# A change to a kernel

A Trainium2 kernel in raw Bass. Each change is traced through the code before it is run; then its result is given, and at the end why.

## The inputs

From the reference program:

~~~python
kernel_name = 'mk_xattn_ffn_d1_seqx_r8_21a750'
~~~

The reference program's inputs, by name, type and shape:

~~~text
x: float32 [16, 128, 256]
ctx_2048: float32 [16, 128, 256]
L0_xattn_Wq: float32 [256, 256]
L0_xattn_Wk: float32 [64, 256]
L0_xattn_Wv: float32 [64, 256]
L0_xattn_Wfc: float32 [256, 256]
L0_xattn_bfc: float32 [256]
L0_ffn_w_router: float32 [256, 16]
L0_ffn_we1: float32 [16, 256, 128]
L0_ffn_we3: float32 [16, 256, 128]
L0_ffn_we2: float32 [16, 128, 256]
L0_ffn_ws1: float32 [256, 512]
L0_ffn_ws3: float32 [256, 512]
L0_ffn_ws2: float32 [512, 256]
~~~

## The kernel

This version passes the check below.

~~~python
import concourse.bass as bass
from concourse import mybir
from contextlib import ExitStack
P = 128
D = 256
KC = D // P
NB = 16
S = 128
T = NB * S
HD = 8
GROUPS, GH = 8, 4
HEADS = GROUPS * GH
QUADS = 4
HALVES = GROUPS // QUADS
PARTS = 3
GROUP_ROWS = QUADS * HD
ROWS = PARTS * GROUP_ROWS
SCALE = 1.0 / HD ** 0.5
EPS = 1e-5
CH = 512
NC = T // CH
CT = CH // P
E = 16
TOP = 4
SHARED = 4
UNITS = SHARED + E
WU = 3 * D
EARLY = 6
QCOLS = HALVES * GH * S
STACKS = 4
PAIRS = GROUPS // 2
PR = PAIRS
QR = 2
VW = 32
GR = 3
LATE = 3
def build(nc, x, ctxT, WqT, WkT, WvT, WfcT, bfc, wr, W, out):
    f32, f32r, f16, bf16 = mybir.dt.float32, mybir.dt.float32r, mybir.dt.float16, mybir.dt.bfloat16
    ALU, ACT, AX = mybir.AluOpType, mybir.ActivationFunctionType, mybir.AxisListType.X
    q_dram = nc.dram_tensor("q_scratch", [ROWS, HALVES * GH, T], f32, kind="Internal").ap()
    x_t = x.rearrange("(b p) d -> p b d", p=P)
    out_t = out.rearrange("(b p) d -> p b d", p=P)
    ctx_t = ctxT.rearrange("(k p) t -> p k t", p=P)
    def weight_view(w):
        return w.rearrange("(k p) n -> p k n", p=P)
    with ExitStack() as ctx:
        def sb(name, shape, dt, where=ctx):
            return where.enter_context(nc.sbuf_tensor(name, shape, dt))
        def sem(name):
            return ctx.enter_context(nc.semaphore(name))
        ident = sb("ident", [P, P], f32)
        xres = sb("xres", [P, NB, D], f32)
        stats = sb("stats", [P, NB, 6], f32)
        mv = sb("mv", [P, NB, 2], f32)
        rstd = sb("rstd", [P, NB], f32)
        var = sb("var", [P, NB], f32)
        root = sb("root", [P, NB], f32)
        warm = sb("warm", [P, 1], f32)
        shift = sb("shift", [P, NB], f32)
        newton = sb("newton", [P, NB], f32)
        wr_raw = sb("wr_raw", [P, KC, E], f32)
        wr_cut = sb("wr_cut", [P, KC, 2, E], f32r)
        pair = sb("pair", [2 * E, E], f32)
        raw = [sb(f"raw{i}", [P, WU], f32) for i in range(2)]
        Wu = [sb(f"W{u}", [P, 2, WU], f32r) for u in range(EARLY)]
        att = ExitStack()
        with att:
            wq = sb("wq", [P, KC, D], f32, att)
            wk = sb("wk", [P, KC, HALVES * ROWS], f32, att)
            wv = sb("wv", [P, KC, GROUPS * HD], f32, att)
            wfc = sb("wfc", [P, KC, D], f32, att)
            bias = sb("bias", [P, D], f32, att)
            cT = sb("cT", [P, KC, T], f32, att)
            xn = sb("xn", [P, CT, D], f32, att)
            xT = sb("xT", [P, KC, CH], f32, att)
            qhl = [sb(f"qhl{c}", [P, HALVES, 2, CH], f32r, att) for c in range(QR)]
            kst = sb("kst", [P, HALVES, T], f32r, att)
            minus_hi = sb("minus_hi", [P, 1], f32, att)
            in_part = sb("in_part", [P, PARTS, QUADS], f32, att)
            own = sb("own", [P, QUADS], f32, att)
            vres = sb("vres", [P, CT, GROUPS, HD], f32, att)
            V3 = sb("V3", [P, NB, GROUPS, VW], bf16, att)
            qs = [sb(f"qs{i}", [P, QCOLS], f32r, att) for i in range(STACKS)]
            ks = [sb(f"ks{i}", [P, QUADS, HALVES, S], f32r, att) for i in range(STACKS)]
            p32 = [sb(f"p32_{i}", [P, 2 * GH * S], f32, att) for i in range(PR)]
            phi = [sb(f"phi_{i}", [P, 2 * GH * S], f16, att) for i in range(PR)]
            plo = [sb(f"plo_{i}", [P, 2 * GH * S], f16, att) for i in range(PR)]
            mx = [sb(f"mx{i}", [P, QUADS, HALVES, GH], f32, att) for i in range(STACKS)]
            mrow = [sb(f"mrow{i}", [HEADS, P], f32r, att) for i in range(STACKS)]
            rden = sb("rden", [P, HEADS // 2], f32, att)
            osum = sb("osum", [P, HEADS // 2, HD], f32, att)
            O = sb("O", [P, D], f32, att)
            OT = sb("OT", [P, KC, P], f32, att)
        ex = ExitStack()
        with ex:
            Wu += [sb(f"W{u}", [P, 2, WU], f32r, ex) for u in range(EARLY, UNITS - LATE)]
            x2hi = sb("x2hi", [P, KC, T], f32r, ex)
            x2lo = sb("x2lo", [P, KC, T], f32r, ex)
            cwT = sb("cwT", [2 * E, T], f32r, ex)
            sel = sb("sel", [2 * E, E, P], f32r, ex)
            h = [sb(f"h{i}", [P, CH], f32, ex) for i in range(2)]
            ghi = [sb(f"ghi{i}", [P, CH], f32r, ex) for i in range(GR)]
            glo = [sb(f"glo{i}", [P, CH], f32r, ex) for i in range(GR)]
            router = ExitStack()
            with router:
                xn2 = [sb(f"xn2_{i}", [P, CT, D], f32, router) for i in range(2)]
                lg = sb("lg", [P, NB, E], f32, router)
                pr = sb("pr", [P, NB, E], f32, router)
                above = sb("above", [P, NB, E], f32, router)
                tie = sb("tie", [P, NB, E], f32, router)
                rank = [sb("rank", [P, NB, E], f32, router), lg]
                top8 = sb("top8", [P, NB, 8], f32, router)
                cw = sb("cw", [P, NB, 2, E], f32, router)
                one = sb("one", [P, NB, 1], f32, router)
            Wu += [sb(f"W{u}", [P, 2, WU], f32r, ex) for u in range(UNITS - LATE, UNITS)]
        logitsT = [xn2[c // 2][0:2 * E, 2 * (c % 2):2 * (c % 2) + 2, :].rearrange("p t d -> p (t d)") for c in range(NC)]
        ysb = [raw[m][:, 0:CH] for m in range(KC)]
        def banks(shapes):
            with ExitStack() as here:
                return [here.enter_context(nc.psum_tensor(name, shape, f32)) for name, shape in shapes]
        psQ0, psQ1, psT, psK, psV = banks([("psQ0", [P, CH]), ("psQ1", [P, CH]), ("psT", [P, KC, CH]),
                                           ("psK", [ROWS, CH]), ("psV", [P, 2 * CT, GROUPS * HD])])
        psQ = [psQ0, psQ1]
        psST0, psST1, psO, psM, psS0, psS1 = banks([
            ("psST0", [P, 2 * GH * S]), ("psST1", [P, 2 * GH * S]), ("psO", [P, HEADS // 2, VW]), ("psM", [P, 2 * D]),
            ("psS0", [P, GH * S]), ("psS1", [P, GH * S])])
        psS, psST = [psS0, psS1], [psST0, psST1]
        psH0, psH1, psG0, psG1, psC0, psC1, psY0, psY1 = banks([
            (name, [P, CH]) for name in ("psH0", "psH1", "psG0", "psG1", "psC0", "psC1", "psY0", "psY1")])
        psH, psG, psC, psY = [psH0, psH1], [psG0, psG1], [psC0, psC1], [psY0, psY1]
        x2_banks = [psC, psY]
        x_in = [sem(f"x_in{c}") for c in range(NC)]
        ctx_in = [sem(f"ctx_in{c}") for c in range(NC)]
        wq_in, wk_in, wv_in, wfc_in, bias_in, wr_in = (sem(n) for n in (
            "wq_in", "wk_in", "wv_in", "wfc_in", "bias_in", "wr_in"))
        raw_in = [sem(f"raw_in{i}") for i in range(2)]
        ident_zero, ident_made, fill_made = sem("ident_zero"), sem("ident_made"), sem("fill_made")
        ks_zero, ks_ready, ks_made = sem("ks_zero"), sem("ks_ready"), sem("ks_made")
        ks_other_made, own_made = sem("ks_other_made"), sem("own_made")
        part_ones, part_made = sem("part_ones"), sem("part_made")
        dve_steps = sem("dve_steps")
        warm_made, var_made, root_made = sem("warm_made"), sem("var_made"), sem("root_made")
        rstd_made = sem("rstd_made")
        xn_made, xT_psum, xT_made = sem("xn_made"), sem("xT_psum"), sem("xT_made")
        k_psum, v_psum, q_psum = sem("k_psum"), sem("v_psum"), sem("q_psum")
        k_hi_made, k_lo_made, v_made = sem("k_hi_made"), sem("k_lo_made"), sem("v_made")
        q_hi_made, q_lo_made = sem("q_hi_made"), sem("q_lo_made")
        stacked = [sem(f"stacked{c}") for c in range(NC)]
        stack_in = [sem(f"stack_in{i}") for i in range(STACKS)]
        bias_added = sem("bias_added")
        s_psum, max_made, maxT_psum, row_made = sem("s_psum"), sem("max_made"), sem("maxT_psum"), sem("row_made")
        row_in = [sem(f"row_in{i}") for i in range(STACKS)]
        st_psum, phi_made, p32_made, plo_made = sem("st_psum"), sem("phi_made"), sem("p32_made"), sem("plo_made")
        pv_done, o_read, half_made = sem("pv_done"), sem("o_read"), sem("half_made")
        oT_psum, oT_made, fc_done, x1_made = sem("oT_psum"), sem("oT_made"), sem("fc_done"), sem("x1_made")
        w_hi, w_lo, wr_made = sem("w_hi"), sem("w_lo"), sem("wr_made")
        x2_psum, x2_hi_made, x2_lo_made = sem("x2_psum"), sem("x2_hi_made"), sem("x2_lo_made")
        logitsT_psum, logitsT_made = sem("logitsT_psum"), sem("logitsT_made")
        logits, shifted, exps, cw_made = sem("logits"), sem("shifted"), sem("exps"), sem("cw_made")
        cwT_psum, cwT_made, sel_zero, sel_made = sem("cwT_psum"), sem("cwT_made"), sem("sel_zero"), sem("sel_made")
        up_done, gate_done, silu_done, prod_done = sem("up_done"), sem("gate_done"), sem("silu_done"), sem("prod_done")
        ghi_made, glo_made, down_done = sem("ghi_made"), sem("glo_made"), sem("down_done")
        y_made, yT_psum, final, stored = sem("y_made"), sem("yT_psum"), sem("final"), sem("stored")
        class Steps:
            def __init__(self, eng, s):
                self.eng, self.s, self.n = eng, s, 0
            def link(self, ins):
                ins.then_inc(self.s, 1)
                self.n = self.n + 1
                self.eng.wait_ge(self.s, self.n)
        def known(v):
            return isinstance(v, int)
        def wait(eng, s, v):
            if not known(v) or v > 0:
                eng.wait_ge(s, v)
        def batches(eng, body, peeled=1):
            for b in range(peeled):
                body(b, b % STACKS, b // STACKS)
            with eng.Fori(0, (NB - STACKS) // STACKS) as i:
                for u in range(peeled, STACKS + peeled):
                    body(STACKS * i + u, u % STACKS, i + u // STACKS)
            for b in range(NB - STACKS + peeled, NB):
                body(b, b % STACKS, b // STACKS)
        CUTS = ((0, 1), (2, 3), (4, 5), ())
        Q_PART, K_PART = (0, 1, 0), (0, 0, 1)
        def first(b):
            return known(b) and b == 0
        def last(b):
            return known(b) and b == NB - 1
        def slot_after(slot, turn, by):
            return (slot + by) % STACKS, turn + (slot + by) // STACKS
        def exists(b):
            return not known(b) or 0 <= b < NB
        STACKED = 16 * PARTS * HALVES
        def g_slot_used(n, u):
            return n - (GR - 1) if u >= GR else n - (UNITS % GR) + 1 if u < UNITS % GR else n - (UNITS % GR) - GR + 1
        block = ctx.enter_context(nc.Block())
        @block.sync
        def _(sp):
            for c in range(NC):
                cs, bs = slice(c * CH, (c + 1) * CH), slice(c * CT, (c + 1) * CT)
                sp.dma_start(cT[:, :, cs], ctx_t[:, :, cs]).then_inc(ctx_in[c], 16)
                sp.dma_start(xres[:, bs, :], x_t[:, bs, :]).then_inc(x_in[c], 16)
            sp.dma_start(bias[:], bfc.partition_broadcast(P)).then_inc(bias_in, 16)
            sp.dma_start(wfc[:], weight_view(WfcT)).then_inc(wfc_in, 16)
            sp.dma_start(wr_raw[:], weight_view(wr)).then_inc(wr_in, 16)
            def load_stack(b, slot):
                sp.dma_start(qs[slot][0:ROWS, :].bitcast(f32).rearrange("p (g t) -> p g t", t=S),
                             q_dram.rearrange("p g (b t) -> p g b t", t=S)[:, :, bass.ds(b, 1), :]
                             .rearrange("p g b t -> p g (b t)")).then_inc(stack_in[slot], 16)
            def store(c, part):
                for half in range(HALVES):
                    sp.dma_start(q_dram[part * GROUP_ROWS:(part + 1) * GROUP_ROWS, half * GH:(half + 1) * GH,
                                        c * CH:(c + 1) * CH].rearrange("r j t -> j r t"),
                                 qhl[c % QR][:, half, Q_PART[part], :].bitcast(f32)).then_inc(stacked[c], 16)
            def load_row(b, slot):
                sp.wait_ge(row_made, b + 1)
                sp.dma_start(qs[slot][ROWS:ROWS + QUADS, :].bitcast(f32), mrow[slot][:].bitcast(f32))\
                  .then_inc(row_in[slot], 16)
            for c in range(NC):
                if c == NC - 1:
                    sp.wait_ge(fill_made, STACKS)
                    load_row(0, 0)
                sp.wait_ge(q_hi_made, HALVES * (c + 1))
                for part in (0, 2):
                    store(c, part)
                sp.wait_ge(q_lo_made, HALVES * (c + 1))
                store(c, 1)
                if c == 0:
                    sp.wait_ge(stacked[0], STACKED)
                    for b in range(STACKS):
                        load_stack(b, b)
            def sp_batch(b, slot, turn):
                if not first(b):
                    load_row(b, slot)
                if first(b):
                    for c in range(1, NC):
                        sp.wait_ge(stacked[c], STACKED)
                elif exists(b + STACKS - 1):
                    sp.wait_ge(st_psum, PAIRS * b)
                    load_stack(b + STACKS - 1, (slot + STACKS - 1) % STACKS)
            batches(sp, sp_batch)
            for c in range(NC):
                sp.wait_ge(final, 2 * (c + 1))
                sp.dma_start(out_t[:, c * CT:(c + 1) * CT, :], xres[:, c * CT:(c + 1) * CT, :]).then_inc(stored, 16)
            sp.wait_ge(stored, 16 * NC)
        @block.scalar
        def _(act):
            act.dma_start(wk[:], weight_view(WkT)).then_inc(wk_in, 16)
            act.dma_start(wv[:], weight_view(WvT)).then_inc(wv_in, 16)
            act.dma_start(wq[:], weight_view(WqT)).then_inc(wq_in, 16)
            def roots(c, bs):
                act.wait_ge(var_made, c + 1)
                act.activation(root[:, bs], var[:, bs], ACT.Sqrt).then_inc(root_made, 1)
            act.wait_ge(warm_made, 1)
            act.activation(warm[:], warm[:], ACT.Sqrt)
            def high_k(c, half):
                act.wait_ge(k_psum, HALVES * c + half + 1)
                act.activation(kst[0:ROWS, half, c * CH:(c + 1) * CH], psK[:], ACT.Copy).then_inc(k_hi_made, 1)
            def norm_x(c):
                act.wait_ge(rstd_made, c + 1)
                wait(act, xT_psum, c)
                for t in range(CT):
                    b = c * CT + t
                    act.activation(xn[:, t, :], xres[:, b, :], ACT.Identity, bias=shift[:, b:b + 1],
                                   scale=rstd[:, b:b + 1]).then_inc(xn_made, 1)
            def high_w(u):
                act.wait_ge(raw_in[u % 2], 16 * (u // 2 + 1))
                act.activation(Wu[u][:, 0, :], raw[u % 2][:], ACT.Copy).then_inc(w_hi, 1)
            def block_keys(b, slot):
                for quad in range(QUADS - 1, QUADS):
                    ins = act.activation(ks[slot][0:ROWS, quad, :, :], kst[0:ROWS, :, bass.ds(b * S, S)].bitcast(f32),
                                         ACT.Copy, scale=own[0:ROWS, quad:quad + 1])
                ins.then_inc(ks_other_made, 1)
            roots(0, slice(0, CT))
            for c in range(NC):
                high_k(c, 0)
                if c == 0:
                    norm_x(0)
                act.wait_ge(xT_psum, c + 1)
                wait(act, q_psum, 2 * c)
                act.activation(xT[:], psT[:], ACT.Copy).then_inc(xT_made, 1)
                if c + 1 < NC:
                    roots(c + 1, slice((c + 1) * CT, (c + 2) * CT))
                high_k(c, 1)
                if c + 1 < NC:
                    norm_x(c + 1)
                for half in range(HALVES):
                    act.wait_ge(q_psum, 2 * c + half + 1)
                    if half == 0 and c >= QR:
                        act.wait_ge(stacked[c - QR], STACKED)
                    act.activation(qhl[c % QR][:, half, 0, :], psQ[half][:], ACT.Copy).then_inc(q_hi_made, 1)
                for u in CUTS[c]:
                    high_w(u)
                if c == 0:
                    act.wait_ge(own_made, 1)
                    act.wait_ge(k_lo_made, HALVES)
                if c < 2:
                    block_keys(c, c)
            act.wait_ge(k_lo_made, HALVES * NC)
            def act_oT(b):
                act.wait_ge(oT_psum, b + 1)
                act.activation(OT[:].rearrange("p k t -> p (k t)"), psM[:, 0:D], ACT.Copy).then_inc(oT_made, 1)
            def act_batch(b, slot, turn):
                for p in range(PAIRS):
                    n, r = PAIRS * b + p, p
                    if p == 1 and exists(b + 2):
                        block_keys(b + 2, (slot + 2) % STACKS)
                    act.wait_ge(st_psum, n + 1)
                    wait(act, pv_done, n - PR + 1)
                    act.activation(phi[r][:], psST[p % 2][:], ACT.Exp, scale=SCALE).then_inc(phi_made, 1)
                    wait(act, plo_made, n - PR + 1)
                    act.activation(p32[r][:], psST[p % 2][:], ACT.Exp, scale=SCALE).then_inc(p32_made, 1)
                    if p == 3 and exists(b - 1):
                        act_oT(b - 1)
            batches(act, act_batch, peeled=2)
            act_oT(NB - 1)
            roots(NC, slice(0, NB))
            def high_x2(c):
                act.wait_ge(x2_psum, c + 1)
                for k in range(KC):
                    act.activation(x2hi[:, k, c * CH:(c + 1) * CH], x2_banks[c % 2][k][:], ACT.Copy)\
                       .then_inc(x2_hi_made, 1)
            def silu(n, u):
                act.wait_ge(up_done, n + 1)
                wait(act, glo_made, n - 1)
                act.activation(h[u % 2][:], psH[u % 2][:], ACT.Silu).then_inc(silu_done, 1)
            def high_g(n, u):
                act.wait_ge(prod_done, n + 1)
                wait(act, down_done, g_slot_used(n, u))
                act.activation(ghi[u % GR][:], h[u % 2][:], ACT.Copy).then_inc(ghi_made, 1)
            high_x2(0)
            high_x2(1)
            silu(0, 0)
            high_x2(2)
            high_g(0, 0)
            high_x2(3)
            silu(1, 1)
            high_g(1, 1)
            for c in range(NC):
                act.wait_ge(logitsT_psum, c + 1)
                act.activation(logitsT[c], psC[c % 2][0:2 * E, :], ACT.Copy)\
                   .then_inc(logitsT_made, 1)
            act.wait_ge(shifted, 1)
            act.activation(pr[:], lg[:], ACT.Exp).then_inc(exps, 1)
            for u in range(2, SHARED):
                silu(u, u)
                high_g(u, u)
            for c in range(NC):
                act.wait_ge(cwT_psum, c + 1)
                act.activation(cwT[:, c * CH:(c + 1) * CH], psC[c % 2][0:2 * E, :], ACT.Copy).then_inc(cwT_made, 1)
            def act_y(c):
                act.wait_ge(down_done, UNITS * (c + 1))
                for m in range(KC):
                    act.activation(ysb[m], psY[m][:], ACT.Copy).then_inc(y_made, 1)
            def act_chunk(c):
                for u in range(SHARED if first(c) else 0, UNITS):
                    silu(UNITS * c + u, u)
                    high_g(UNITS * c + u, u)
                    if u == 1:
                        act_y(c - 1)
            act_chunk(0)
            with act.Fori(1, NC) as c:
                act_chunk(c)
            act_y(NC - 1)
        @block.gpsimd
        def _(pool):
            pool.memset(ident[:], 0.0).then_inc(ident_zero, 1)
            pool.wait_ge(ident_zero, 1)
            pool.affine_select(out=ident[:], in_=ident[:], compare_op=ALU.not_equal, fill=1.0, base=0,
                               pattern=[[-1, P]], channel_multiplier=1).then_inc(ident_made, 1)
            def load_raw(u):
                wait(pool, w_lo, u - 1)
                pool.dma_start(raw[u % 2][:], W[u]).then_inc(raw_in[u % 2], 16)
            def cut_lo(u):
                pool.wait_ge(w_hi, u + 1)
                pool.tensor_tensor(Wu[u][:, 1, :], raw[u % 2][:], Wu[u][:, 0, :].bitcast(f32), ALU.subtract)\
                    .then_inc(w_lo, 1)
                if u + 2 < UNITS:
                    load_raw(u + 2)
            pool.memset(in_part[:], 1.0).then_inc(part_ones, 1)
            pool.wait_ge(part_ones, 1)
            pool.affine_select(out=in_part[:], in_=in_part[:], compare_op=ALU.is_ge, fill=0.0, base=0,
                               pattern=[[-GROUP_ROWS, PARTS], [-HD, QUADS]], channel_multiplier=1).then_inc(part_ones, 1)
            pool.wait_ge(part_ones, 2)
            pool.affine_select(out=in_part[:], in_=in_part[:], compare_op=ALU.is_ge, fill=0.0, base=HD - 1,
                               pattern=[[GROUP_ROWS, PARTS], [HD, QUADS]], channel_multiplier=-1).then_inc(part_made, 1)
            load_raw(0)
            load_raw(1)
            pool.wait_ge(part_made, 1)
            for slot in range(STACKS):
                rows = ks[slot][ROWS:P, :, :, :].rearrange("p q h t -> p q (h t)")
                pool.memset(ks[slot][ROWS:P, :, :, :].bitcast(f32), 0.0).then_inc(ks_zero, 1)
                pool.memset(qs[slot][ROWS:P, :].bitcast(f32), 0.0).then_inc(fill_made, 1)
                pool.wait_ge(ks_zero, slot + 1)
                pool.wait_ge(fill_made, slot + 1)
                pool.affine_select(out=rows, in_=rows.bitcast(f32), compare_op=ALU.not_equal, fill=-1.0, base=0,
                                   pattern=[[-1, QUADS], [0, HALVES * S]], channel_multiplier=1).then_inc(ks_ready, 1)
                pool.wait_ge(ks_ready, slot + 1)
            pool.wait_ge(bias_in, 16)
            for c in range(NC):
                pool.wait_ge(xn_made, CT * (c + 1))
                here = xres[:, c * CT:(c + 1) * CT, :]
                pool.tensor_tensor(here, here, bias[:].unsqueeze(1).broadcast_to([P, CT, D]), ALU.add)\
                    .then_inc(bias_added, 1)
                for u in CUTS[c]:
                    cut_lo(u)
            def pool_batch(b, slot, turn):
                for p in range(PAIRS):
                    n, r = PAIRS * b + p, p
                    pool.wait_ge(p32_made, n + 1)
                    wait(pool, pv_done, n - PR + 1)
                    pool.tensor_tensor(plo[r][:], p32[r][:], phi[r][:], ALU.subtract).then_inc(plo_made, 1)
            batches(pool, pool_batch)
            pool.wait_ge(x1_made, NB)
            pool.memset(sel[:].bitcast(f32), 0.0).then_inc(sel_zero, 1)
            for part in range(2):
                pool.wait_ge(sel_zero, part + 1)
                pool.affine_select(out=sel[:], in_=sel[:].bitcast(f32), compare_op=ALU.not_equal, fill=1.0,
                                   base=-E * part, pattern=[[-1, E], [0, P]], channel_multiplier=1)\
                    .then_inc(sel_zero if part == 0 else sel_made, 1)
            for u in range(EARLY, UNITS):
                cut_lo(u)
        @block.vector
        def _(dve):
            steps = Steps(dve, dve_steps)
            def variances(bs):
                for b in range(bs.start, bs.stop):
                    ins = dve.bn_aggr(mv[:, b, :], stats[:, b, :])
                steps.link(ins)
                dve.tensor_scalar(var[:, bs], mv[:, bs, 1], EPS, None, ALU.add).then_inc(var_made, 1)
            def make_rstd(times, bs):
                dve.wait_ge(root_made, times)
                steps.link(dve.reciprocal(rstd[:, bs], root[:, bs]))
                steps.link(dve.tensor_tensor(newton[:, bs], rstd[:, bs], rstd[:, bs], ALU.mult))
                steps.link(dve.tensor_tensor(newton[:, bs], newton[:, bs], var[:, bs], ALU.mult))
                steps.link(dve.tensor_scalar(newton[:, bs], newton[:, bs], -0.5, 1.5, ALU.mult, ALU.add))
                steps.link(dve.tensor_tensor(rstd[:, bs], rstd[:, bs], newton[:, bs], ALU.mult))
                dve.scalar_tensor_tensor(shift[:, bs], mv[:, bs, 0], -1.0, rstd[:, bs], ALU.mult, ALU.mult)\
                   .then_inc(rstd_made, 1)
            def cut_hi(u):
                dve.wait_ge(raw_in[u % 2], 16 * (u // 2 + 1))
                dve.tensor_copy(Wu[u][:, 0, :], raw[u % 2][:]).then_inc(w_hi, 1)
            def normed(to, b):
                return dve.tensor_scalar(to, xres[:, b, :], mv[:, b, 0:1], rstd[:, b:b + 1], ALU.subtract, ALU.mult)
            def maximum(b, g, slot):
                dve.wait_ge(s_psum, GROUPS * b + g + 1)
                if g == 0:
                    wait(dve, maxT_psum, b - STACKS + 2)
                dve.tensor_reduce(mx[slot][:, :, g // GH, g % GH], psS[g % 2][:].rearrange("p (q t) -> p q t", q=QUADS),
                                  AX, ALU.max).then_inc(max_made, 1)
            def max_row(b, slot):
                dve.wait_ge(maxT_psum, b + 1)
                dve.tensor_copy(mrow[slot][:], psM[0:HEADS, 0:P]).then_inc(row_made, 1)
            def first_maxima(i):
                for g in (2 * i, 2 * i + 1):
                    maximum(0, g, 0)
            dve.memset(V3[:, :, :, 3 * HD:3 * HD + 1], 1.0)
            dve.memset(warm[:], 1.0).then_inc(warm_made, 1)
            steps.link(dve.memset(minus_hi[:], 0.0))
            dve.memset(minus_hi[2 * GROUP_ROWS:ROWS, :], -1.0)
            def tiles(c):
                return slice(c * CT, (c + 1) * CT)
            def stats_x(c):
                dve.wait_ge(x_in[c], 16)
                for b in range(c * CT, (c + 1) * CT):
                    ins = dve.bn_stats(stats[:, b, :], xres[:, b, :])
                steps.link(ins)
                variances(tiles(c))
            def keys_lo(c, half):
                here = kst[0:ROWS, half, c * CH:(c + 1) * CH]
                dve.wait_ge(k_hi_made, HALVES * c + half + 1)
                dve.scalar_tensor_tensor(here, here.bitcast(f32), minus_hi[0:ROWS, :], psK[:], ALU.mult, ALU.add)\
                   .then_inc(k_lo_made, 1)
            def block_keys(b, slot):
                for quad in range(QUADS - 1):
                    ins = dve.tensor_scalar(ks[slot][0:ROWS, quad, :, :],
                                            kst[0:ROWS, :, bass.ds(b * S, S)].bitcast(f32),
                                            own[0:ROWS, quad:quad + 1], None, ALU.mult)
                ins.then_inc(ks_made, 1)
            def values_cut(c):
                dve.wait_ge(v_psum, c + 1)
                vps = psV[:, 0:CT, :].rearrange("p t (g d) -> p t g d", g=GROUPS)
                part = [V3[:, c * CT:(c + 1) * CT, :, HD * i:HD * (i + 1)] for i in range(3)]
                steps.link(dve.tensor_copy(part[0], vps))
                steps.link(dve.tensor_tensor(vres[:], vps, part[0], ALU.subtract))
                steps.link(dve.tensor_copy(part[1], vres[:]))
                steps.link(dve.tensor_tensor(vres[:], vres[:], part[1], ALU.subtract))
                dve.tensor_copy(part[2], vres[:]).then_inc(v_made, 1)
            def maxima_in(c, i):
                if c == NC - 1:
                    first_maxima(i)
            stats_x(0)
            make_rstd(1, tiles(0))
            dve.wait_ge(part_made, 1)
            dve.tensor_reduce(own[:], in_part[:].rearrange("p s q -> p q s"), AX, ALU.add).then_inc(own_made, 1)
            dve.wait_ge(own_made, 1)
            for c in range(NC):
                keys_lo(c, 0)
                maxima_in(c, 0)
                if c + 1 < NC:
                    stats_x(c + 1)
                values_cut(c)
                if c + 1 < NC:
                    make_rstd(c + 2, tiles(c + 1))
                maxima_in(c, 1)
                keys_lo(c, 1)
                maxima_in(c, 2)
                for half in range(HALVES):
                    dve.wait_ge(q_hi_made, HALVES * c + half + 1)
                    if half == 0 and c >= QR:
                        dve.wait_ge(stacked[c - QR], STACKED)
                    dve.tensor_tensor(qhl[c % QR][:, half, 1, :], psQ[half][:], qhl[c % QR][:, half, 0, :].bitcast(f32),
                                      ALU.subtract).then_inc(q_lo_made, 1)
                    if half == 0:
                        maxima_in(c, 3)
                        if c == NC - 1:
                            max_row(0, 0)
                if c == 0:
                    dve.wait_ge(k_lo_made, HALVES)
                if c < 2:
                    block_keys(c, c)
            def combine(b, half):
                dve.wait_ge(pv_done, PAIRS * b + 2 * half + 2)
                wait(dve, half_made, 2 * b + half)
                dve.reciprocal(rden[:], psO[:, :, 3 * HD])
                dve.tensor_reduce(osum[:], psO[:, :, 0:3 * HD].rearrange("p h (s d) -> p h d s", s=3), AX, ALU.add)\
                   .then_inc(o_read, 1)
                dve.wait_ge(o_read, 2 * b + half + 1)
                if half == 0:
                    wait(dve, oT_psum, b)
                dve.tensor_tensor(O[:, half * P:(half + 1) * P].rearrange("p (h d) -> p h d", d=HD), osum[:],
                                  rden[:].unsqueeze(2).broadcast_to([P, HEADS // 2, HD]), ALU.mult)\
                   .then_inc(half_made, 1)
            def x1_tile(b):
                return xres[:, bass.ds(b, 1), :].rearrange("p b d -> p (b d)")
            def residual(b):
                dve.wait_ge(fc_done, b + 1)
                dve.tensor_tensor(x1_tile(b), psM[:, D:2 * D], x1_tile(b), ALU.add).then_inc(x1_made, 1)
            def x1_stats(b):
                dve.wait_ge(x1_made, b + 1)
                dve.bn_stats(stats[:, bass.ds(b, 1), :].rearrange("p b s -> p (b s)"), x1_tile(b))
            def dve_batch(b, slot, turn):
                one_on, two_on = ((slot + i) % STACKS for i in (1, 2))
                if exists(b - 1):
                    combine(b - 1, 0)
                if exists(b + 1):
                    for g in (4, 5):
                        maximum(b + 1, g, one_on)
                if exists(b - 2):
                    residual(b - 2)
                if exists(b + 2):
                    wait(dve, st_psum, PAIRS * (b - 1))
                    block_keys(b + 2, two_on)
                if exists(b + 1):
                    for g in (6, 7):
                        maximum(b + 1, g, one_on)
                if exists(b - 1):
                    combine(b - 1, 1)
                if exists(b + 1):
                    max_row(b + 1, one_on)
                if exists(b + 2):
                    for g in (0, 1):
                        maximum(b + 2, g, two_on)
                if exists(b - 2):
                    x1_stats(b - 2)
                if exists(b + 2):
                    for g in (2, 3):
                        maximum(b + 2, g, two_on)
            for g in range(4):
                maximum(1, g, 1)
            dve.wait_ge(bias_added, NC)
            batches(dve, dve_batch, peeled=2)
            combine(NB - 1, 0)
            residual(NB - 2)
            combine(NB - 1, 1)
            residual(NB - 1)
            x1_stats(NB - 2)
            x1_stats(NB - 1)
            steps.link(dve.tensor_copy(newton[:], rstd[:]))
            def products(n, u):
                hu = h[u % 2][:]
                dve.wait_ge(silu_done, n + 1)
                dve.wait_ge(gate_done, n + 1)
                if u < SHARED:
                    dve.scalar_tensor_tensor(hu, hu, 1.0 / (TOP + 1), psG[u % 2][:], ALU.mult, ALU.mult)\
                       .then_inc(prod_done, 1)
                else:
                    steps.link(dve.tensor_tensor(hu, hu, psG[u % 2][:], ALU.mult))
                    dve.tensor_tensor(hu, hu, psC[u % 2][:], ALU.mult).then_inc(prod_done, 1)
            def low_g(n, u):
                dve.wait_ge(ghi_made, n + 1)
                wait(dve, down_done, g_slot_used(n, u))
                dve.tensor_tensor(glo[u % GR][:], h[u % 2][:], ghi[u % GR][:].bitcast(f32), ALU.subtract)\
                   .then_inc(glo_made, 1)
            def norm_x2(c):
                wait(dve, x2_psum, c - 1)
                for t in range(CT):
                    normed(xn2[c % 2][:, t, :], c * CT + t).then_inc(xn_made, 1)
            def low_x2(c):
                for k in range(KC):
                    dve.wait_ge(x2_hi_made, KC * c + k + 1)
                    here = slice(c * CH, (c + 1) * CH)
                    dve.tensor_tensor(x2lo[:, k, here], x2_banks[c % 2][k][:], x2hi[:, k, here].bitcast(f32),
                                      ALU.subtract).then_inc(x2_lo_made, 1)
            variances(slice(0, NB))
            make_rstd(NC + 1, slice(0, NB))
            dve.wait_ge(rstd_made, NC + 1)
            norm_x2(0)
            norm_x2(1)
            dve.wait_ge(wr_in, 16)
            steps.link(dve.tensor_copy(wr_cut[:, :, 0, :], wr_raw[:]))
            dve.tensor_tensor(wr_cut[:, :, 1, :], wr_raw[:], wr_cut[:, :, 0, :].bitcast(f32), ALU.subtract)
            dve.tensor_tensor(pair[:], ident[0:2 * E, 0:E], ident[0:2 * E, E:2 * E], ALU.add).then_inc(wr_made, 1)
            low_x2(0)
            norm_x2(2)
            low_x2(1)
            norm_x2(3)
            products(0, 0)
            low_x2(2)
            low_g(0, 0)
            low_x2(3)
            products(1, 1)
            cut_hi(EARLY)
            low_g(1, 1)
            cut_hi(EARLY + 1)
            dve.wait_ge(logits, 1)
            lps = psC[0][:, 0:NB * E].rearrange("p (b e) -> p b e", e=E)
            per_expert = [P, NB, E]
            steps.link(dve.tensor_reduce(one[:, :, 0], lps, AX, ALU.max))
            dve.tensor_tensor(lg[:], lps, one[:].broadcast_to(per_expert), ALU.subtract).then_inc(shifted, 1)
            dve.wait_ge(exps, 1)
            steps.link(dve.tensor_reduce(one[:, :, 0], pr[:], AX, ALU.add))
            steps.link(dve.reciprocal(one[:], one[:]))
            steps.link(dve.tensor_tensor(pr[:], pr[:], one[:].broadcast_to(per_expert), ALU.mult))
            for b in range(NB):
                ins = dve.max(top8[:, b, :], pr[:, b, :])
            steps.link(ins)
            fourth = top8[:, :, TOP - 1:TOP].broadcast_to(per_expert)
            dve.tensor_tensor(above[:], pr[:], fourth, ALU.is_gt)
            steps.link(dve.tensor_tensor(tie[:], pr[:], fourth, ALU.is_equal))
            steps.link(dve.tensor_reduce(one[:, :, 0], above[:], AX, ALU.add))
            products(2, 2)
            src = tie
            for i in range(4):
                dst, step = rank[i % 2], 1 << i
                dve.tensor_copy(dst[:, :, 0:step], src[:, :, 0:step])
                steps.link(dve.tensor_tensor(dst[:, :, step:], src[:, :, step:], src[:, :, 0:E - step], ALU.add))
                src = dst
            low_g(2, 2)
            cut_hi(EARLY + 2)
            steps.link(dve.tensor_tensor(rank[0][:], src[:], one[:].broadcast_to(per_expert), ALU.add))
            steps.link(dve.scalar_tensor_tensor(rank[1][:], rank[0][:], float(TOP), tie[:], ALU.is_le, ALU.mult))
            steps.link(dve.tensor_tensor(rank[0][:], rank[1][:], above[:], ALU.add))
            steps.link(dve.tensor_tensor(lg[:], rank[0][:], pr[:], ALU.mult))
            steps.link(dve.tensor_reduce(one[:, :, 0], lg[:], AX, ALU.add))
            steps.link(dve.reciprocal(one[:], one[:]))
            steps.link(dve.tensor_scalar(one[:], one[:], TOP / (TOP + 1.0), None, ALU.mult))
            steps.link(dve.tensor_tensor(lg[:], lg[:], one[:].broadcast_to(per_expert), ALU.mult))
            steps.link(dve.tensor_copy(cw[:, :, 0, :].bitcast(f32r), lg[:]))
            dve.tensor_tensor(cw[:, :, 1, :].bitcast(f32r), lg[:], cw[:, :, 0, :], ALU.subtract).then_inc(cw_made, 1)
            def add_y(c):
                dve.wait_ge(yT_psum, c + 1)
                for i in range(2):
                    here = xres[:, bass.ds(c * CT + 2 * i, 2), :].rearrange("p b d -> p (b d)")
                    dve.tensor_tensor(here, psC[i][:], here, ALU.add).then_inc(final, 1)
            for u in range(3, UNITS):
                products(u, u)
                low_g(u, u)
                if EARLY + u < UNITS:
                    if EARLY + u >= UNITS - LATE:
                        dve.wait_ge(cwT_psum, NC)
                    cut_hi(EARLY + u)
            base = steps.n
            with dve.Fori(1, NC) as c:
                steps.n = base + E * (c - 1)
                for u in range(UNITS):
                    products(UNITS * c + u, u)
                    low_g(UNITS * c + u, u)
                    if u == 3:
                        add_y(c - 1)
            add_y(NC - 1)
        @block.tensor
        def _(pe):
            mm = pe.matmul
            def scores(b, g, slot, turn):
                if g == 0:
                    pe.wait_ge(stack_in[slot], 16 * (turn + 1))
                    pe.wait_ge(ks_made, b + 1)
                    pe.wait_ge(ks_other_made, b + 1)
                    if known(b) and b == 0:
                        pe.wait_ge(ks_ready, STACKS)
                wait(pe, max_made, GROUPS * b + g - 1)
                mm(psS[g % 2][:], qs[slot][0:ROWS, g * S:(g + 1) * S], ks[slot][0:ROWS, :, g // GH, :],
                   start=True, stop=True).then_inc(s_psum, 1)
            def maxima_T(b, slot):
                pe.wait_ge(max_made, GROUPS * (b + 1))
                pe.transpose(psM[0:HEADS, 0:P], mx[slot][:].rearrange("p q h j -> p (q h j)"), ident[:]).then_inc(maxT_psum, 1)
            def keys(c, half):
                wait(pe, k_lo_made, HALVES * c + half)
                for k in range(KC):
                    ins = mm(psK[:], wk[:, k, half * ROWS:(half + 1) * ROWS], cT[:, k, c * CH:(c + 1) * CH],
                             start=k == 0, stop=k == KC - 1)
                ins.then_inc(k_psum, 1)
            def scores_in(c, i):
                if c == NC - 1:
                    for g in (2 * i, 2 * i + 1):
                        scores(0, g, 0, 0)
            def queries(c, half):
                wait(pe, q_lo_made, HALVES * (c - 1) + half + 1)
                for k in range(KC):
                    ins = mm(psQ[half][:], wq[:, k, half * P:(half + 1) * P], xT[:, k, :],
                             start=k == 0, stop=k == KC - 1)
                ins.then_inc(q_psum, 1)
            def x_turned(c):
                if c == 0:
                    pe.wait_ge(ident_made, 1)
                wait(pe, xT_made, c)
                for t in range(CT):
                    pe.wait_ge(xn_made, c * CT + t + 1)
                    for k in range(KC):
                        ins = pe.transpose(psT[:, k, t * P:(t + 1) * P], xn[:, t, k * P:(k + 1) * P], ident[:])
                ins.then_inc(xT_psum, 1)
            def values_of(c):
                if c == 0:
                    pe.wait_ge(wv_in, 16)
                wait(pe, v_made, c)
                for t in range(CT):
                    for k in range(KC):
                        ins = mm(psV[:, t, :], cT[:, k, (c * CT + t) * P:(c * CT + t + 1) * P], wv[:, k, :],
                                 start=k == 0, stop=k == KC - 1)
                ins.then_inc(v_psum, 1)
            for c in range(NC):
                if c == 0:
                    pe.wait_ge(wk_in, 16)
                pe.wait_ge(ctx_in[c], 16)
                keys(c, 0)
                if c == 0:
                    values_of(c)
                x_turned(c)
                scores_in(c, 0)
                if c > 0:
                    values_of(c)
                scores_in(c, 1)
                keys(c, 1)
                scores_in(c, 2)
                if c == 0:
                    pe.wait_ge(wq_in, 16)
                pe.wait_ge(xT_made, c + 1)
                queries(c, 0)
                scores_in(c, 3)
                queries(c, 1)
            pe.wait_ge(v_made, NC)
            maxima_T(0, 0)
            def scores_T(b, p, slot, turn):
                wait(pe, p32_made, PAIRS * b + p - 1)
                if p == 0:
                    pe.wait_ge(row_in[slot], 16 * (turn + 1))
                for i in range(2):
                    g = 2 * p + i
                    half = g // QUADS
                    ins = mm(psST[p % 2][:, i * GH * S:(i + 1) * GH * S], ks[slot][:, g % QUADS, half, :],
                             qs[slot][:, half * GH * S:(half + 1) * GH * S], start=True, stop=True)
                ins.then_inc(st_psum, 1)
            def values(b, p):
                r = p
                if p % 2 == 0:
                    wait(pe, o_read, 2 * b + p // 2)
                pe.wait_ge(phi_made, PAIRS * b + p + 1)
                pe.wait_ge(plo_made, PAIRS * b + p + 1)
                for i in range(2 * GH):
                    g = 2 * p + i // GH
                    v = V3[:, bass.ds(b, 1), g, 0:3 * HD + 1].rearrange("p b d -> p (b d)")
                    to = psO[:, (p % 2) * 2 * GH + i, 0:3 * HD + 1]
                    mm(to, phi[r][:, i * S:(i + 1) * S], v, start=True, stop=False)
                    ins = mm(to, plo[r][:, i * S:(i + 1) * S], v, start=False, stop=True)
                ins.then_inc(pv_done, 1)
            def transpose_O(b):
                pe.wait_ge(half_made, 2 * (b + 1))
                pe.wait_ge(row_made, min(b + 3, NB) if known(b) else b + 3)
                for k in range(KC):
                    ins = pe.transpose(psM[:, k * P:(k + 1) * P], O[:, k * P:(k + 1) * P], ident[:])
                ins.then_inc(oT_psum, 1)
            def project(b):
                pe.wait_ge(oT_made, b + 1)
                for k in range(KC):
                    ins = mm(psM[:, D:2 * D], OT[:, k, :], wfc[:, k, :], start=k == 0, stop=k == KC - 1)
                ins.then_inc(fc_done, 1)
            def pe_batch(b, slot, turn):
                one_on, two_on = slot_after(slot, turn, 1), slot_after(slot, turn, 2)
                scores_T(b, 0, slot, turn)
                if exists(b - 1):
                    values(b - 1, 1)
                if exists(b - 2):
                    project(b - 2)
                if exists(b + 1):
                    scores(b + 1, 4, *one_on)
                    scores(b + 1, 5, *one_on)
                scores_T(b, 1, slot, turn)
                if exists(b - 1):
                    values(b - 1, 2)
                if exists(b + 1):
                    scores(b + 1, 6, *one_on)
                    scores(b + 1, 7, *one_on)
                scores_T(b, 2, slot, turn)
                if exists(b - 1):
                    values(b - 1, 3)
                if exists(b + 2):
                    scores(b + 2, 0, *two_on)
                if exists(b + 1):
                    maxima_T(b + 1, one_on[0])
                if exists(b + 2):
                    scores(b + 2, 1, *two_on)
                scores_T(b, 3, slot, turn)
                values(b, 0)
                if exists(b - 1):
                    transpose_O(b - 1)
                if exists(b + 2):
                    scores(b + 2, 2, *two_on)
                    scores(b + 2, 3, *two_on)
            for g in range(4):
                scores(1, g, 1, 0)
            pe.wait_ge(xT_made, NC)
            pe.wait_ge(k_lo_made, HALVES * NC)
            pe.wait_ge(q_lo_made, HALVES * NC)
            pe.wait_ge(wfc_in, 16)
            batches(pe, pe_batch, peeled=2)
            project(NB - 2)
            for p in (1, 2, 3):
                values(NB - 1, p)
            transpose_O(NB - 1)
            project(NB - 1)
            def transpose_x2(c):
                wait(pe, x2_lo_made, KC * (c - 1))
                for t in range(CT):
                    pe.wait_ge(xn_made, NB + c * CT + t + 1)
                    for k in range(KC):
                        ins = pe.transpose(x2_banks[c % 2][k][:, t * P:(t + 1) * P],
                                           xn2[c % 2][:, t, k * P:(k + 1) * P], ident[:])
                ins.then_inc(x2_psum, 1)
            def router_logits():
                pe.wait_ge(wr_made, 1)
                pe.wait_ge(x2_lo_made, KC * NC)
                for c in range(NC):
                    wait(pe, logitsT_made, c - 1)
                    i = 0
                    for k in range(KC):
                        for xs in (x2hi, x2lo):
                            ins = mm(psC[c % 2][0:2 * E, :], wr_cut[:, k, :, :].rearrange("p a e -> p (a e)"), xs[:, k, c * CH:(c + 1) * CH],
                                     start=i == 0, stop=i == 2 * KC - 1)
                            i += 1
                    ins.then_inc(logitsT_psum, 1)
                pe.wait_ge(logitsT_made, NC)
                for b in range(NB):
                    ins = mm(psC[0][:, b * E:(b + 1) * E], logitsT[b // CT][:, (b % CT) * P:(b % CT + 1) * P], pair[:],
                             start=True, stop=True)
                ins.then_inc(logits, 1)
            def cut_products(to, w, col, c):
                i = 0
                for k in range(KC):
                    at = w[:, 0, col + k * P:col + (k + 1) * P], w[:, 1, col + k * P:col + (k + 1) * P]
                    for ws, xv in ((at[0], x2hi), (at[1], x2hi), (at[0], x2lo)):
                        ins = mm(to, ws, xv[:, k, bass.ds(c * CH, CH)], start=i == 0, stop=i == 3 * KC - 1)
                        i += 1
                return ins
            def up(c, u):
                n = UNITS * c + u
                pe.wait_ge(w_lo, u + 1)
                wait(pe, silu_done, n - 1)
                cut_products(psH[u % 2][:], Wu[u], 0, c).then_inc(up_done, 1)
                wait(pe, prod_done, n - 1)
                if SHARED <= u < SHARED + 2 and not first(c):
                    pe.wait_ge(final, 2 * c)
                ins = cut_products(psG[u % 2][:], Wu[u], D, c)
                if u >= SHARED:
                    ins = mm(psC[u % 2][:], sel[:, u - SHARED, :], cwT[:, bass.ds(c * CH, CH)], start=True, stop=True)
                ins.then_inc(gate_done, 1)
            def down(c, u):
                if u == 0:
                    wait(pe, y_made, KC * c)
                pe.wait_ge(glo_made, UNITS * c + u + 1)
                for m in range(KC):
                    at = 2 * D + m * P
                    i = 0
                    for wp, gs in ((0, ghi), (1, ghi), (0, glo)):
                        ins = mm(psY[m][:], Wu[u][:, wp, at:at + P], gs[u % GR][:], start=u == 0 and i == 0,
                                 stop=u == UNITS - 1 and i == 2)
                        i += 1
                ins.then_inc(down_done, 1)
            def transpose_y(c):
                pe.wait_ge(y_made, KC * (c + 1))
                pe.wait_ge(prod_done, UNITS * (c + 1))
                for t in range(CT):
                    for m in range(KC):
                        ins = pe.transpose(psC[t // 2][:, ((t % 2) * KC + m) * P:((t % 2) * KC + m + 1) * P],
                                           ysb[m][:, t * P:(t + 1) * P], ident[:])
                ins.then_inc(yT_psum, 1)
            def pe_chunk(c, start=0):
                for u in range(start, UNITS):
                    if u == SHARED and first(c):
                        weights_T()
                        pe.wait_ge(sel_made, 1)
                    up(c, u)
                    if u < 2:
                        down(c - 1, UNITS - 2 + u)
                    else:
                        if u == 2 and not first(c):
                            transpose_y(c - 1)
                        down(c, u - 2)
            def weights_T():
                pe.wait_ge(cw_made, 1)
                for c in range(NC):
                    wait(pe, cwT_made, c - 1)
                    for t in range(CT):
                        ins = pe.transpose(psC[c % 2][0:2 * E, t * P:(t + 1) * P],
                                           cw[:, c * CT + t, :, :].rearrange("p a e -> p (a e)"), ident[:])
                    ins.then_inc(cwT_psum, 1)
                pe.wait_ge(cwT_made, NC)
            transpose_x2(0)
            transpose_x2(1)
            pe.wait_ge(x2_lo_made, KC)
            up(0, 0)
            transpose_x2(2)
            transpose_x2(3)
            up(0, 1)
            router_logits()
            pe_chunk(0, 2)
            with pe.Fori(1, NC) as c:
                pe_chunk(c)
            down(NC - 1, UNITS - 2)
            down(NC - 1, UNITS - 1)
            transpose_y(NC - 1)
def kernel(x, ctx_2048, L0_xattn_Wq, L0_xattn_Wk, L0_xattn_Wv, L0_xattn_Wfc, L0_xattn_bfc, L0_ffn_w_router,
           L0_ffn_we1, L0_ffn_we3, L0_ffn_we2, L0_ffn_ws1, L0_ffn_ws3, L0_ffn_ws2):
    import numpy as np
    import concourse.bacc as bacc
    from concourse.bass_utils import run_bass_kernel_spmd
    def halves_of(w):
        return np.concatenate([w[..., k * P:(k + 1) * P, :] for k in range(KC)], axis=-1)
    def columns(w):
        return np.stack([w[:, u * P:(u + 1) * P] for u in range(SHARED)])
    a = {k: np.asarray(v) for k, v in dict(
        x=x, ctx=ctx_2048, Wq=L0_xattn_Wq, Wk=L0_xattn_Wk, Wv=L0_xattn_Wv, Wfc=L0_xattn_Wfc, bfc=L0_xattn_bfc,
        wr=L0_ffn_w_router, we1=L0_ffn_we1, we3=L0_ffn_we3, we2=L0_ffn_we2, ws1=L0_ffn_ws1, ws3=L0_ffn_ws3,
        ws2=L0_ffn_ws2).items()}
    wq = a["Wq"].reshape(HALVES, QUADS, GH, HD, D).transpose(0, 2, 1, 3, 4).reshape(D, D)
    shared = np.concatenate([halves_of(columns(a["ws1"])), halves_of(columns(a["ws3"])),
                             a["ws2"].reshape(SHARED, P, D)], axis=-1)
    experts = np.concatenate([halves_of(a["we1"]), halves_of(a["we3"]), a["we2"]], axis=-1)
    wk = np.repeat(a["Wk"].reshape(HALVES, 1, GROUP_ROWS, D), PARTS, axis=1).reshape(HALVES * ROWS, D)
    arrays = {
        "x": a["x"].reshape(T, D), "ctxT": a["ctx"].reshape(T, D).T, "WqT": wq.T, "WkT": wk.T, "WvT": a["Wv"].T,
        "WfcT": a["Wfc"].T, "bfc": a["bfc"], "wr": a["wr"], "W": np.concatenate([shared, experts]),
    }
    nc = bacc.Bacc("TRN2", target_bir_lowering=False, num_devices=1)
    args, given = {}, {}
    for name, v in arrays.items():
        v = np.ascontiguousarray(v)
        given[f"in_{name}"] = v
        args[name] = nc.dram_tensor(f"in_{name}", v.shape, mybir.dt.from_np(v.dtype), kind="ExternalInput").ap()
    out = nc.dram_tensor("out_0", (T, D), mybir.dt.float32, kind="ExternalOutput").ap()
    build(nc, out=out, **args)
    got = run_bass_kernel_spmd(nc, [given], core_ids=[0])
    return got.results[0]["out_0"].reshape(NB, S, D)
~~~

## The check

Each version is built for the chip and then run in the instruction-level simulator with its race detector on. The run must end, and the outputs must be finite and agree with the reference within bounds. A version can fail by a data race, a semaphore race, a deadlock, NaN or inf, wrong values, a read of memory that it has not written, or a refusal by the build. The simulator fills memory that was never written with NaN and refuses most reads of bytes that still belong to an earlier tile.

## Change 1, to the kernel above

~~~diff
--- before.py
+++ after.py
@@ -547,26 +547,25 @@
                 if exists(b + 1):
                     for g in (4, 5):
                         maximum(b + 1, g, one_on)
-                if exists(b - 2):
-                    residual(b - 2)
                 if exists(b + 2):
                     wait(dve, st_psum, PAIRS * (b - 1))
                     block_keys(b + 2, two_on)
                 if exists(b + 1):
                     for g in (6, 7):
                         maximum(b + 1, g, one_on)
+                    max_row(b + 1, one_on)
                 if exists(b - 1):
                     combine(b - 1, 1)
-                if exists(b + 1):
-                    max_row(b + 1, one_on)
                 if exists(b + 2):
                     for g in (0, 1):
                         maximum(b + 2, g, two_on)
                 if exists(b - 2):
-                    x1_stats(b - 2)
+                    residual(b - 2)
                 if exists(b + 2):
                     for g in (2, 3):
                         maximum(b + 2, g, two_on)
+                if exists(b - 2):
+                    x1_stats(b - 2)
             for g in range(4):
                 maximum(1, g, 1)
             dve.wait_ge(bias_added, NC)
~~~

### Trace

1. The single hunk sits in `dve_batch`.
   - `residual(b - 2)` moves from before `block_keys` to after `maximum(b + 2, 0..1)`. It reads `psM[:, D:2*D]`, writes `xres`, and increments `x1_made`.
   - `max_row(b + 1)` moves ahead of `combine(b - 1, 1)`. It reads `psM[0:32, 0:128]`, writes `mrow`, and increments `row_made`.
   - `x1_stats(b - 2)` moves to the end. It reads `xres` and writes `stats`.
   - No shape or buffer changes. `psM` is [128, 512] fp32, which is 2 KiB and one bank, shared by `maxima_T`, `transpose_O` and `project`.

2. Does the earlier `max_row` hang? Take b=2. `max_row(3)` waits `maxT_psum` 4, from `maxima_T(3)`, which waits `max_made` 32, supplied by `maximum(3, 7)` just above it on the Vector queue. Before `maxima_T(3)` the PE queue has `values(1, 2)`, needing `o_read` 3 from `combine(1, 0)`, already issued first in the batch. `values(1, 3)` needs no `o_read`. `scores(4, 0)` needs `max_made` 31, from `maximum(3, 6)`. All precede `max_row(3)`, so no cycle.

3. Does the later `residual` hang? At b=2 `residual(0)` waits `fc_done` 1, from `project(0)`, early in PE batch 2. That needs `oT_made` 1, from `act_oT(0)` in ACT batch 1. `maximum(4, 1)` before it needs `s_psum` 34 from `scores(4, 1)`, which needs `max_made` 32. Nothing on PE waits on `x1_made`. At b=15 the maxima vanish and the same holds, so deadlock is out.

4. `x1_stats(b - 2)` still follows its residual and has `dve.wait_ge(x1_made, b + 1)`. `x1_made` is incremented only by this queue, in order 1..16, so that read closes.

5. What now orders `residual(0)` (b=2) against the next PE writes to bank `psM`? The first is `maxima_T(3)`. `residual(0)` follows `maximum(4, 1)`, which waits for `scores(4, 1)`, issued after `maxima_T(3)` on PE. The Trainium skill's TensorE page says matmuls start and complete in program order, so that transpose is finished. This pair is ordered, in the opposite direction from before.

6. The second is `transpose_O(1)`, PE batch 2. Its waits are `half_made` 4 and `row_made` 4.
   - `half_made` 4 comes from `combine(1, 1)`.
   - `row_made` 4 comes from `max_row(3)`.
   - In the old order both followed `residual(0)` on the Vector queue, so they carried it. Now both precede it.
   - The PE work between, `scores(4, 1)`, `scores_T(2, 3)` and `values(2, 0)`, waits on `max_made` 32, `p32_made`, `phi_made`, `plo_made` and `o_read` 4 (again `combine(1, 1)`). None comes after `residual(0)`.
   - So the transpose writes `psM[:, 0:256]` while Vector may read `psM[:, 256:512]`. Bytes are disjoint, but bank and quadrants are the same. The Trainium skill's PSUM page says such a PE write with a Vector read collides even at disjoint columns, and asks for a semaphore guard by bank.

7. Is there also an overlap of bytes? `project(1)` in PE batch 3 writes `psM[:, D:2 * D]`, exactly what `residual(0)` reads. Its route:
   - `scores(4, 3)` needs `max_made` 34, from `maximum(4, 1)`, which is the instruction group right before `residual(0)`.
   - `scores_T(3, 0)` needs `p32_made` 11 and `row_in` from `row_made` 4.
   - `values(2, 1)` needs `phi_made` and `plo_made` 10.
   - `project(1)` itself needs `oT_made` 2, from ACT after `transpose_O(1)`.
   
   The only later Vector result, `maximum(4, 2)`, is first required by `scores(4, 4)`, after `project(1)`. The write-after-read is therefore unordered too.

8. ACT also reads this bank: `act_oT(1)` reads `psM[:, 0:D]` once `oT_psum` is 2, and no wait on either side orders it with `residual(0)`. That is a further ACT-with-Vector pair on one bank.

9. Middle trip b=8: `residual(6)` against `transpose_O(7)`, whose waits are `half_made` 16 and `row_made` 10, both before it. Last trip b=15: `residual(13)` against `transpose_O(14)` with `half_made` 30, then `project(14)` after the loop with `oT_made` 15. The hole is in every trip from b=2.

10. Weighing: no hang, no bad operand and no unwritten read was found. The missing order between `residual(b - 2)` and both `transpose_O(b - 1)` (same bank) and `project(b - 1)` (same bytes) holds on every trip, independent of timing. A stale or overwritten sum would be a possible consequence only. The forecast is that the race detector reports an unordered access on `psM`, first around b=2.

Verdict before the run: it fails with a data race (chance of passing: 5 in 100).

### Result

The version failed with a data race.

~~~text
PsumBankConflict: PSUM bank conflict (core 0): DVE READ(psM) and the earlier PE WRITE(psM) both use PSUM bank 5, partitions 0-31, and nothing orders them: the earlier instruction is PE instruction #308 and engine DVE is only synchronized with PE instructions through #288.
Prior Instruction I-3061 :  PE Matmult out=[dt.float32@psM_set+128:[[512, 128], [1, 128]]] in=[dt.float32@ident_set:[[128, 128], [1, 128]], dt.float32@O_set+128:[[256, 128], [1, 128]]] start_tensor_calc=True stop_tensor_calc=True is_transpose=True tile_size=(128, 128) tile_position=(0, 0)  update:S[oT_psum]++1
Current Instruction I-1558 : DVE TensorTensor out=[dt.float32@xres_set:R[DVE_tmp_1563][[4096, 128], [1, 256]]] in=[dt.float32@psM_set+256:[[512, 128], [1, 256]], dt.float32@xres_set:R[DVE_tmp_1563][[4096, 128], [1, 256]]] op=AluOpType.add  update:S[x1_made]++1
~~~

## Trying a fix

Step 6 found it: the DVE READ is `residual`, the earlier PE WRITE #308 is `transpose_O`'s second transpose, on PSUM bank 5, partitions 0-31; DVE had synchronized through #288. A repair must make `transpose_O(b)` wait for `x1_made` b; that also orders `project(b)` and `act_oT(b)`.

~~~diff
--- before.py
+++ after.py
@@ -777,4 +777,5 @@
             def transpose_O(b):
                 pe.wait_ge(half_made, 2 * (b + 1))
+                wait(pe, x1_made, b)
                 pe.wait_ge(row_made, min(b + 3, NB) if known(b) else b + 3)
                 for k in range(KC):
~~~

In batch b, `transpose_O(b - 1)` now waits for `residual(b - 2)`, whose needs, `project(b - 2)` and `scores(b + 2, 1)`, stand earlier on PE, so no cycle forms. After the loop, `residual(NB - 2)` needs only `project(NB - 2)` and earlier work. `b` of 0 skips the wait. The later PE writes and ACT's read inherit the order. A second fault hidden by the moved `max_row` remains possible but was not found. Chance of passing: 93 in 100.

The patched version passed the check.

The patched version passed, in simulation and not on a chip, so the added wait cures the fault. It gives up overlap of `transpose_O(b)` with `residual(b - 1)` and keeps every move. "A repair must" is too strong: `residual` ahead of `combine(b - 1, 1)` also gives the order. "needs only `project(NB - 2)` and earlier work" is false: `combine(NB - 1, 0)` before it needs `values(NB - 1, 1)`, still ahead of the transpose.

## Why change 1 failed

The PSUM page of the Trainium skill decides: a TensorE write and a VectorE read in one bank and quadrant collide even at disjoint columns. In the passing kernel `residual(b - 2)` stood before `combine(b - 1, 1)` and `max_row(b + 1, one_on)`, so the waits on `half_made` and `row_made` covered it. By that page a chip would be harmed if the two overlap: an error and wrong data. Not run.

The trace in hindsight. The forecast was right. Step 6 decided it, and it holds: both waits of the transpose are met before `residual(0)`. The result settles the pair with `transpose_O`. The byte overlap with `project(1)` (step 7) and the ACT read `act_oT(1)` (step 8) were not reported, since the run stopped earlier; the code supports both, and the patched version closes both, since they follow `transpose_O(1)`, which now waits for `x1_made`. In step 7 "The only later Vector result" is too narrow: `maximum(4, 3)` also comes after `residual(0)`, but it is first required by `scores(4, 5)`, also after `project(1)`, so the conclusion of the step stands. The trip b=2 is likely, not printed.

To carry over. When a PSUM read is moved later on its queue, go through the accesses that other engines make to that bank. For each that should come later, check that a wait on it, or ahead of it on its queue, is signalled, directly or through other engines, by the read itself or by a compute instruction or a drain still behind it. Otherwise the read must itself be ordered after that access, as step 5 finds for `maxima_T(3)`.
